# A change to a kernel

A Trainium2 kernel in Tile for eight cores. Each change is traced through the code before it is run; then its result is given, and at the end why.

## The inputs

From the reference program:

~~~python
kernel_name = 'mk_sandwich_d1_jaxref_r4_4d6cee'
~~~

The reference program's inputs, by name, type and shape, before any split over the cores:

~~~text
L0_attn_x: bfloat16 [8, 512, 256]
L0_attn_norm_w: bfloat16 [256]
L0_attn_norm_b: bfloat16 [256]
L0_attn_in_w: bfloat16 [1024, 256]
L0_attn_in_b: bfloat16 [1024]
L0_attn_conv_w: bfloat16 [512, 1, 4]
L0_attn_conv_b: bfloat16 [512]
L0_attn_xproj_w: bfloat16 [33, 512]
L0_attn_A_log: bfloat16 [16]
L0_attn_D: bfloat16 [512]
L0_attn_out_w: bfloat16 [256, 512]
L0_attn_out_b: bfloat16 [256]
L0_ffn_n1_w: bfloat16 [256]
L0_ffn_n2_w: bfloat16 [256]
L0_ffn_wq: bfloat16 [256, 256]
L0_ffn_wk: bfloat16 [256, 256]
L0_ffn_wv: bfloat16 [256, 256]
L0_ffn_wo: bfloat16 [256, 256]
L0_ffn_qn_w: bfloat16 [16]
L0_ffn_kn_w: bfloat16 [16]
L0_ffn_gate_w: bfloat16 [4, 256]
L0_ffn_e0_up: bfloat16 [512, 256]
L0_ffn_e0_down: bfloat16 [256, 512]
L0_ffn_e1_w1: bfloat16 [512, 256]
L0_ffn_e1_w2: bfloat16 [512, 256]
L0_ffn_e1_down: bfloat16 [256, 512]
L0_ffn_e2_l1: bfloat16 [512, 256]
L0_ffn_e2_l2: bfloat16 [512, 512]
L0_ffn_e2_l3: bfloat16 [512, 512]
L0_ffn_e2_l4: bfloat16 [256, 512]
L0_ffn_e3_down: bfloat16 [256, 256]
L0_ffn_e3_up: bfloat16 [512, 256]
L0_ffn_e3_out: bfloat16 [256, 512]
~~~

## The kernel

This version passes the check below.

~~~python
import concourse.bass as bass
import concourse.tile as tile
from concourse import mybir
from concourse.replica_groups import get_cc_xor_peer_info
ACT = mybir.ActivationFunctionType
ALU = mybir.AluOpType
F32 = mybir.dt.float32
F16 = mybir.dt.float16
BF16 = mybir.dt.bfloat16
AX = mybir.AxisListType
LN_EPS = 1e-5
RMS_EPS = 1.1920929e-07
FMAX = 3.0e38
def input_shard_spec():
    return {"L0_attn_x": (("core_a", "core_b", "hbm"), None, None)}
def kernel(tc, ins, outs):
    nc = tc.nc
    out = outs[0]
    v, s, g, pe, sp = nc.vector, nc.scalar, nc.gpsimd, nc.tensor, nc.sync
    I = {k.replace("L0_attn_", "a_").replace("L0_ffn_", "f_"): t[:] for k, t in ins.items()}
    from contextlib import ExitStack
    with ExitStack() as es:
        cst = es.enter_context(tc.sbuf_pool(name="cst", bufs=1))
        wk = es.enter_context(tc.sbuf_pool(name="wk", bufs=2))
        big = es.enter_context(tc.psum_pool(name="big", bufs=2))
        sm = es.enter_context(tc.psum_pool(name="sm", bufs=4))
        es.enter_context(tc.manual_schedule(engines={mybir.EngineType.Activation}))
        def C(shape, dt, name):
            return cst.tile(shape, dt, name=name)
        def W(shape, dt, name, bufs=2):
            return wk.tile(shape, dt, name=name, tag=name, bufs=bufs)
        def bigt(shape=(128, 4, 256)):
            return big.tile(list(shape), F32, name="bigp", tag="bigp")
        def smt(shape, dt=F32):
            return sm.tile(list(shape), dt, name="smp", tag="smp")
        def wload(key, name, O, nI, lo=0):
            t = C([128, nI, O], BF16, name)
            sp.dma_start_transpose(out=t[:], in_=I[key][lo:lo + O, :])
            return t
        s.preload_act_table(ACT.Silu)
        x_sb = C([128, 4, 256], BF16, "x_sb")
        xv = I["a_x"][0].rearrange("(t p) c -> p t c", p=128)
        sp.dma_start(out=x_sb[:, 0:2, :], in_=xv[:, 0:2, :])
        sp.dma_start(out=x_sb[:, 2:4, :], in_=xv[:, 2:4, :])
        in_wT = wload("a_in_w", "in_wT", 1024, 2)
        v1 = C([12, 128], BF16, "v1")
        v2 = C([12, 128], BF16, "v2")
        cw = C([4, 512], BF16, "cw")
        s.dma_start(out=v1[0:2, :], in_=I["a_norm_w"].rearrange("(n p) -> n p", p=128))
        s.dma_start(out=v1[2:4, :], in_=I["a_norm_b"].rearrange("(n p) -> n p", p=128))
        s.dma_start(out=v1[4:12, :], in_=I["a_in_b"].rearrange("(n p) -> n p", p=128))
        s.dma_start(out=cw[:], in_=I["a_conv_w"].rearrange("(n p) o k -> n (p o k)", p=128))
        s.dma_start(out=v2[0:4, :], in_=I["a_conv_b"].rearrange("(n p) -> n p", p=128))
        s.dma_start(out=v2[4:8, :], in_=I["a_D"].rearrange("(n p) -> n p", p=128))
        s.dma_start(out=v2[8:10, :], in_=I["f_n1_w"].rearrange("(n p) -> n p", p=128))
        s.dma_start(out=v2[10:12, :], in_=I["f_n2_w"].rearrange("(n p) -> n p", p=128))
        xp = C([16, 512], BF16, "xp")
        s.dma_start(out=xp[:], in_=I["a_xproj_w"][17:33, :])
        out_wT = wload("a_out_w", "out_wT", 256, 4)
        outb = C([1, 256], BF16, "outb")
        sp.dma_start(out=outb[:], in_=I["a_out_b"].unsqueeze(0))
        wqkv = C([128, 2, 768], BF16, "wqkv")
        for j, key in enumerate(("f_wq", "f_wk", "f_wv")):
            sp.dma_start_transpose(out=wqkv[:, :, 256 * j:256 * j + 256], in_=I[key])
        wrow = C([1, 2, 128], BF16, "wrow")
        sp.dma_start(out=wrow[:, 0, :].rearrange("o (a b) -> o a b", b=16), in_=I["f_qn_w"].unsqueeze(0).unsqueeze(0).broadcast_to([1, 8, 16]))
        sp.dma_start(out=wrow[:, 1, :].rearrange("o (a b) -> o a b", b=16), in_=I["f_kn_w"].unsqueeze(0).unsqueeze(0).broadcast_to([1, 8, 16]))
        woT = wload("f_wo", "woT", 192, 2, 64)
        gate = C([4, 256], BF16, "gate")
        sp.dma_start(out=gate[:], in_=I["f_gate_w"])
        w1T = wload("f_e1_w1", "w1T", 512, 2)
        w2T = wload("f_e1_w2", "w2T", 512, 2)
        l1T = wload("f_e2_l1", "l1T", 512, 2)
        e0uT = wload("f_e0_up", "e0uT", 512, 2)
        l2T = wload("f_e2_l2", "l2T", 512, 4)
        e3dnT = wload("f_e3_down", "e3dnT", 256, 2)
        l3T = wload("f_e2_l3", "l3T", 512, 4)
        e1dT = wload("f_e1_down", "e1dT", 192, 4, 64)
        e0dT = wload("f_e0_down", "e0dT", 192, 4, 64)
        e3uT = wload("f_e3_up", "e3uT", 512, 2)
        l4T = wload("f_e2_l4", "l4T", 192, 4, 64)
        e3oT = wload("f_e3_out", "e3oT", 192, 4, 64)
        zer = C([128, 512], BF16, "zer")
        g.memset(zer[:], 0.0)
        oneb = C([128, 128], BF16, "oneb")
        idb = C([128, 128], BF16, "idb")
        idh = C([128, 128], F16, "idh")
        g.memset(oneb[:], 1.0)
        for i_ in (idh, idb):
            g.affine_select(out=i_[:], in_=oneb[:], pattern=[[-1, 128]], compare_op=ALU.is_equal,
                            fill=0.0, base=0, channel_multiplier=1)
        def warm(n):
            ps = smt([128, 512])
            for _ in range(n):
                pe.matmul(ps[:], lhsT=zer[:, 0:128], rhs=zer[:], start=True, stop=True)
        warm(14)
        mh = C([128, 8], F32, "mh")
        g.memset(mh[:], -0.5)
        ee = C([128, 8], F32, "ee")
        g.memset(ee[:], 2.718281828459045)
        epsc = C([128, 1], F32, "epsc")
        g.memset(epsc[:], RMS_EPS)
        onesr = C([1, 128], BF16, "onesr")
        g.memset(onesr[:], 2.0)
        sixt = C([16, 128], BF16, "sixt")
        g.memset(sixt[:], 1.0 / 16)
        xiT = C([128, 4, 515], F16, "xiT")
        g.memset(xiT[:, :, 0:3], 0.0)
        vf = C([128, 24], F32, "vf")
        p = smt([128, 12], BF16)
        pe.transpose(out=p[:], in_=v1[:], identity=idb[0:12, 0:12])
        v.tensor_copy(out=vf[:, 0:12], in_=p[:])
        vg = C([128, 16], F32, "vg")
        p = smt([128, 28], BF16)
        cwv = cw[:].rearrange("n (p k) -> n p k", k=4)
        for k in range(4):
            pe.transpose(out=p[:, 12 + 4 * k:16 + 4 * k], in_=cwv[:, :, k], identity=idb[0:4, 0:4])
        pe.transpose(out=p[:, 0:12], in_=v2[:], identity=idb[0:12, 0:12])
        p_late = p
        OFF = {"norm_w": 0, "norm_b": 2, "in_b": 4, "conv_b": 12, "D": 16, "n1": 20, "n2": 22}
        def col(key, i):
            return vf[:, OFF[key] + i:OFF[key] + i + 1]
        dp1 = C([128, 4], F32, "dp1")
        dg = C([128, 4, 4, 128], F16, "dg")
        wc = C([128, 4, 128], F16, "wc")
        mw = C([128, 16], F32, "mw")
        gT = C([128, 2, 4], F16, "gT")
        va = C([128, 4, 16, 17], BF16, "va")
        def consts1():
            v.tensor_copy(out=vg[:], in_=p_late[:, 12:28])
            v.tensor_copy(out=vf[:, 12:24], in_=p_late[:, 0:12])
            for k in range(4):
                for n in range(4):
                    v.tensor_scalar(out=dg[:, k, n, :], in0=idh[:], scalar1=vg[:, 4 * k + n:4 * k + n + 1],
                                    scalar2=None, op0=ALU.mult)
            v.tensor_scalar(out=dp1[:], in0=vf[:, 16:20], scalar1=2.0, scalar2=1.0, op0=ALU.mult, op1=ALU.add)
        def consts2():
            ps = smt([128, 4, 128])
            for k in range(4):
                pe.matmul(ps[:, k, :], lhsT=xp[:, k * 128:(k + 1) * 128], rhs=sixt[:], start=True, stop=True)
            v.tensor_copy(out=wc[:], in_=ps[:])
        def consts3():
            wp = C([1, 128], F32, "wp")
            v.tensor_tensor(out=wp[:], in0=wrow[:, 0, :], in1=wrow[:, 1, :], op=ALU.mult)
            on1 = C([1, 16], F32, "on1")
            g.memset(on1[:], 1.0)
            ps = smt([128, 16])
            pe.matmul(ps[:], lhsT=wp[:], rhs=on1[:], start=True, stop=True)
            m1 = C([128, 2, 8], F32, "m1")
            m2 = C([128, 2, 8], F32, "m2")
            m3 = C([128, 2, 8], F32, "m3")
            g.memset(m1[:], 1.0)
            g.affine_select(out=m2[:], in_=m1[:], pattern=[[0, 2], [-16, 8]], compare_op=ALU.is_ge, fill=0.0,
                            base=0, channel_multiplier=1)
            g.affine_select(out=m3[:], in_=m2[:], pattern=[[0, 2], [16, 8]], compare_op=ALU.is_ge, fill=0.0,
                            base=15, channel_multiplier=-1)
            v.tensor_tensor(out=mw[:], in0=m3[:].rearrange("p a b -> p (a b)"), in1=ps[:], op=ALU.mult)
            g.memset(va[:, :, :, 16:17], 1.0)
        def consts4():
            pg = smt([128, 2, 4], BF16)
            for k in range(2):
                pe.transpose(out=pg[:, k, :], in_=gate[:, k * 128:(k + 1) * 128], identity=idb[0:4, 0:4])
            v.tensor_copy(out=gT[:], in_=pg[:])
        def pw(out_, in_, n):
            g.tensor_tensor(out=out_, in0=in_, in1=mh[:, 0:n], op=ALU.pow)
        rs1 = C([128, 4], F32, "rs1")
        vv = C([128, 4, 256], F16, "vv")
        xnT = C([128, 2, 512], F16, "xnT")
        def lnx(h):
            T = slice(2 * h, 2 * h + 2)
            N = slice(256 * h, 256 * h + 256)
            st = W([128, 2, 6], F32, "st")
            mv = W([128, 2, 2], F32, "mv")
            for t in range(2):
                v.bn_stats(out=st[:, t, :], in_=x_sb[:, 2 * h + t, :])
                v.bn_aggr(out=mv[:, t, :], in_=st[:, t, :])
            rr = W([128, 2, 2], F32, "rr")
            rv = W([128, 2], F32, "rv")
            v.tensor_scalar(out=rr[:, 1, :], in0=mv[:, :, 1], scalar1=1.0 + LN_EPS, scalar2=LN_EPS * LN_EPS,
                            op0=ALU.mult, op1=ALU.add)
            pw(rv[:], rr[:, 1, :], 2)
            v.tensor_scalar(out=rr[:, 0, :], in0=mv[:, :, 1], scalar1=LN_EPS, scalar2=0.25, op0=ALU.add, op1=ALU.mult)
            pw(rs1[:, T], rr[:, 0, :], 2)
            p = smt([128, 2, 2, 128], F16)
            for t in range(2):
                v.tensor_scalar(out=vv[:, 2 * h + t, :], in0=x_sb[:, 2 * h + t, :], scalar1=mv[:, t, 0:1],
                                scalar2=rv[:, t:t + 1], op0=ALU.subtract, op1=ALU.mult)
                for k in range(2):
                    pe.transpose(out=p[:, k, t, :], in_=vv[:, 2 * h + t, k * 128:(k + 1) * 128], identity=idh[:])
            for k in range(2):
                v.tensor_scalar(out=xnT[:, k, N], in0=p[:, k].rearrange("p a b -> p (a b)"),
                                scalar1=col("norm_w", k), scalar2=col("norm_b", k), op0=ALU.mult, op1=ALU.add)
        szT = C([128, 4, 512], F16, "szT")
        xcT = C([128, 4, 512], F16, "xcT")
        yT = C([128, 4, 512], F16, "yT")
        def inproj(h):
            N = slice(256 * h, 256 * h + 256)
            for half in range(2):
                ps = bigt()
                for m in range(4):
                    for k in range(2):
                        c0 = (4 * half + m) * 128
                        pe.matmul(ps[:, m, :], lhsT=in_wT[:, k, c0:c0 + 128], rhs=xnT[:, k, N], start=(k == 0), stop=(k == 1))
                    if half == 0:
                        v.tensor_scalar(out=xiT[:, m, 3 + 256 * h:259 + 256 * h], in0=ps[:, m, :], scalar1=col("in_b", m),
                                        scalar2=None, op0=ALU.add)
                    else:
                        s.activation(szT[:, m, N], ps[:, m, :], ACT.Silu, bias=col("in_b", 4 + m))
        def conv(h):
            N = slice(256 * h, 256 * h + 256)
            ps = bigt()
            for m in range(4):
                for k in range(4):
                    pe.matmul(ps[:, m, :], lhsT=dg[:, k, m, :], rhs=xiT[:, m, 256 * h + k:256 * h + k + 256],
                              start=(k == 0), stop=(k == 3))
                s.activation(xcT[:, m, N], ps[:, m, :], ACT.Silu, bias=col("conv_b", m))
        def gatey(h):
            N = slice(256 * h, 256 * h + 256)
            ps = smt([128, 256])
            for k in range(4):
                pe.matmul(ps[:], lhsT=wc[:, k, :], rhs=xcT[:, k, N], start=(k == 0), stop=(k == 3))
            th = W([128, 256], F16, "th")
            s.activation(th[:], ps[:], ACT.Tanh, scale=0.5)
            t1 = W([128, 4, 256], F16, "t1")
            for m in range(4):
                v.scalar_tensor_tensor(out=t1[:, m, :], in0=th[:], scalar=dp1[:, m:m + 1], in1=xcT[:, m, N],
                                       op0=ALU.add, op1=ALU.mult)
                v.tensor_tensor(out=yT[:, m, N], in0=t1[:, m, :], in1=szT[:, m, N], op=ALU.mult)
        x2 = C([128, 4, 256], F32, "x2")
        x3 = C([128, 4, 256], F32, "x3")
        cm = C([128, 4], F32, "cm")
        hT = C([128, 2, 512], F16, "hT")
        def outln(h):
            T = slice(2 * h, 2 * h + 2)
            r_sb = W([128, 2, 256], F32, "r_sb")
            st = W([128, 2, 6], F32, "st")
            mv = W([128, 2, 2], F32, "mv")
            ra = W([128, 2], F32, "ra")
            rsa = W([128, 2], F32, "rsa")
            for t in range(2):
                ps = smt([128, 256])
                tt = 2 * h + t
                for k in range(4):
                    pe.matmul(ps[:], lhsT=yT[:, k, tt * 128:(tt + 1) * 128], rhs=out_wT[:, k, :], start=(k == 0), stop=False)
                pe.matmul(ps[:], lhsT=onesr[:], rhs=outb[:], start=False, stop=True)
                v.scalar_tensor_tensor(out=r_sb[:, t, :], in0=x_sb[:, tt, :], scalar=rs1[:, tt:tt + 1], in1=ps[:],
                                       op0=ALU.mult, op1=ALU.add)
                v.bn_stats(out=st[:, t, :], in_=r_sb[:, t, :])
                v.bn_aggr(out=mv[:, t, :], in_=st[:, t, :])
            v.tensor_scalar(out=ra[:], in0=mv[:, :, 1], scalar1=4 * LN_EPS, scalar2=None, op0=ALU.add)
            pw(rsa[:], ra[:], 2)
            st3 = W([128, 2, 6], F32, "st3")
            mv3 = W([128, 2, 2], F32, "mv3")
            for t in range(2):
                tt = 2 * h + t
                v.scalar_tensor_tensor(out=x2[:, tt, :], in0=r_sb[:, t, :], scalar=rsa[:, t:t + 1], in1=x_sb[:, tt, :],
                                       op0=ALU.mult, op1=ALU.add)
                v.bn_stats(out=st3[:, t, :], in_=x2[:, tt, :])
                v.bn_aggr(out=mv3[:, t, :], in_=st3[:, t, :])
            rb = W([128, 2, 2], F32, "rb")
            rsb = W([128, 2, 2], F32, "rsb")
            v.tensor_scalar(out=rb[:, 1, :], in0=mv3[:, :, 1], scalar1=1.0 + RMS_EPS, scalar2=RMS_EPS * LN_EPS,
                            op0=ALU.mult, op1=ALU.add)
            pw(rsb[:, 1, :], rb[:, 1, :], 2)
            v.tensor_scalar(out=rb[:, 0, :], in0=mv3[:, :, 1], scalar1=LN_EPS, scalar2=None, op0=ALU.add)
            pw(rsb[:, 0, :], rb[:, 0, :], 2)
            hn = W([128, 2, 256], F16, "hn")
            p = smt([128, 2, 2, 128], F16)
            for t in range(2):
                tt = 2 * h + t
                v.tensor_scalar(out=hn[:, t, :], in0=x2[:, tt, :], scalar1=mv3[:, t, 0:1], scalar2=rsb[:, 1, t:t + 1],
                                op0=ALU.subtract, op1=ALU.mult)
                for k in range(2):
                    pe.transpose(out=p[:, k, t, :], in_=hn[:, t, k * 128:(k + 1) * 128], identity=idh[:])
            v.tensor_tensor(out=hT[:, :, 256 * h:256 * h + 256], in0=p[:].rearrange("p k a b -> p k (a b)"),
                            in1=vf[:, 20:22].unsqueeze(2).broadcast_to([128, 2, 256]), op=ALU.mult)
            nb = W([128, 2], F32, "nb")
            v.scalar_tensor_tensor(out=nb[:], in0=mv3[:, :, 0], scalar=-1.0, in1=rsb[:, 0, :], op0=ALU.mult, op1=ALU.mult)
            for t in range(2):
                s.activation(x3[:, 2 * h + t, :], x2[:, 2 * h + t, :], ACT.Identity, scale=rsb[:, 0, t:t + 1], bias=nb[:, t:t + 1])
            g.tensor_tensor(out=cm[:, T], in0=mv[:, :, 0], in1=rsa[:], op=ALU.mult)
        qT = C([128, 2, 512], F16, "qT")
        kTm = C([128, 16, 512], F16, "kTm")
        def qkv(h):
            N = slice(256 * h, 256 * h + 256)
            p = smt([128, 4, 2, 128], F16)
            for t in range(2):
                tt = 2 * h + t
                ps = bigt([128, 1024])
                for c0, w in ((0, 512), (512, 256)):
                    for k in range(2):
                        pe.matmul(ps[:, c0:c0 + w], lhsT=hT[:, k, tt * 128:(tt + 1) * 128], rhs=wqkv[:, k, c0:c0 + w],
                                  start=(k == 0), stop=(k == 1))
                sq = W([128, 512], F32, "sq")
                s.activation(sq[:], ps[:, 0:512], ACT.Square)
                ss = W([128, 32], F32, "ss")
                v.reduce_sum(out=ss[:], in_=sq[:].rearrange("p (a b) -> p a b", b=16), axis=AX.X)
                s.copy(out=va[:, tt, :, 0:16], in_=ps[:, 512:768].rearrange("p (h d) -> p h d", d=16))
                ln = W([128, 32], F32, "ln")
                s.activation(ln[:], ss[:], ACT.Ln, scale=1.0 / 16, bias=epsc[:])
                rs = W([128, 32], F32, "rs")
                s.activation(rs[:], ln[:], ACT.Exp, scale=-0.5)
                qk = W([128, 512], F16, "qk")
                v.tensor_tensor(out=qk[:].rearrange("p (a b) -> p a b", b=16), in0=ps[:, 0:512].rearrange("p (a b) -> p a b", b=16),
                                in1=rs[:].unsqueeze(2).broadcast_to([128, 32, 16]), op=ALU.mult)
                for b in range(4):
                    pe.transpose(out=p[:, b, t, :], in_=qk[:, b * 128:(b + 1) * 128], identity=idh[:])
            s.copy(out=qT[:, :, N], in_=p[:, 0:2].rearrange("p b t c -> p b (t c)"))
            kh = W([128, 2, 256], F16, "kh")
            v.tensor_copy(out=kh[:], in_=p[:, 2:4].rearrange("p b t c -> p b (t c)"))
            for hd in range(16):
                v.tensor_scalar(out=kTm[:, hd, N], in0=kh[:, hd // 8, :], scalar1=mw[:, hd:hd + 1], scalar2=None, op0=ALU.mult)
        def attn(h, av, heads_):
            if h == 0:
                plan = [(0, 0, 0, 256), (1, 1, 256, 128)]
                width, heads = 384, 2
            else:
                plan = [(0, 2, 0, 256), (1, 2, 256, 256), (2, 2, 512, 256), (3, 3, 768, 128)]
                width, heads = 896, 1
            for h0 in range(*heads_, heads):
                ps = bigt([128, 1024])
                pt = W([128, heads, width], BF16, f"pt{h}", 4)
                for hh in range(heads):
                    hd = h0 + hh
                    for kb, q0, c0, w in plan:
                        pe.matmul(ps[:, 512 * hh + c0:512 * hh + c0 + w], lhsT=kTm[:, hd, kb * 128:(kb + 1) * 128],
                                  rhs=qT[:, hd // 8, q0 * 128:q0 * 128 + w], start=True, stop=True)
                s.activation(pt[:], ps[:].rearrange("p (a b) -> p a b", a=heads)[:, :, 0:width], ACT.Exp, scale=0.25)
                if h == 0:
                    dg_ = [pt[:, :, 0:128], pt[:, :, 256:384]]
                else:
                    dg_ = [pt[:, :, 512:640], pt[:, :, 768:896]]
                for d_ in dg_:
                    g.affine_select(out=d_, in_=d_, pattern=[[0, heads], [1, 128]], compare_op=ALU.is_ge,
                                    fill=0.0, base=0, channel_multiplier=-1)
                for hh in range(heads):
                    hd = h0 + hh
                    for t in range(2):
                        tt = 2 * h + t
                        blks = [(kb, c0 + (tt - q0) * 128) for kb, q0, c0, w in plan if q0 <= tt]
                        for i, (kb, c0) in enumerate(blks):
                            pe.matmul(av[t][:, hd, :], lhsT=pt[:, hh, c0:c0 + 128], rhs=va[:, kb, hd, :],
                                      start=(i == 0), stop=(i == len(blks) - 1))
        xfT = C([128, 2, 512], F16, "xfT")
        def post(h, av):
            ao = W([128, 2, 256], F16, "ao")
            aoT = W([128, 2, 256], F16, "aoT")
            st = W([128, 2, 6], F32, "st5")
            mv = W([128, 2, 2], F32, "mv5")
            ms = W([128, 2], F32, "ms")
            rs = W([128, 2], F32, "rs5")
            p = smt([128, 2, 2, 128], F16)
            for t in range(2):
                rc = W([128, 16], F32, "rc")
                v.reciprocal(out=rc[:], in_=av[t][:, :, 16])
                v.tensor_tensor(out=ao[:, t, :].rearrange("p (h d) -> p h d", d=16), in0=av[t][:, :, 0:16],
                                in1=rc[:].unsqueeze(2).broadcast_to([128, 16, 16]), op=ALU.mult)
                for k in range(2):
                    pe.transpose(out=p[:, k, t, :], in_=ao[:, t, k * 128:(k + 1) * 128], identity=idh[:])
            v.tensor_copy(out=aoT[:], in_=p[:].rearrange("p k a b -> p k (a b)"))
            for t in range(2):
                tt = 2 * h + t
                ps = smt([128, 192])
                for k in range(2):
                    pe.matmul(ps[:], lhsT=aoT[:, k, t * 128:(t + 1) * 128], rhs=woT[:, k, :], start=(k == 0), stop=(k == 1))
                v.tensor_tensor(out=x3[:, tt, 64:256], in0=x3[:, tt, 64:256], in1=ps[:], op=ALU.add)
                v.bn_stats(out=st[:, t, :], in_=x3[:, tt, :])
                v.bn_aggr(out=mv[:, t, :], in_=st[:, t, :])
            v.tensor_tensor(out=ms[:], in0=mv[:, :, 0], in1=mv[:, :, 0], op=ALU.mult)
            v.scalar_tensor_tensor(out=ms[:], in0=ms[:], scalar=RMS_EPS, in1=mv[:, :, 1], op0=ALU.add, op1=ALU.add)
            pw(rs[:], ms[:], 2)
            xfh = W([128, 2, 256], F16, "xfh")
            p = smt([128, 2, 2, 128], F16)
            for t in range(2):
                tt = 2 * h + t
                v.tensor_scalar(out=xfh[:, t, :], in0=x3[:, tt, :], scalar1=rs[:, t:t + 1], scalar2=None, op0=ALU.mult)
                for k in range(2):
                    pe.transpose(out=p[:, k, t, :], in_=xfh[:, t, k * 128:(k + 1) * 128], identity=idh[:])
            v.tensor_tensor(out=xfT[:, :, 256 * h:256 * h + 256], in0=p[:].rearrange("p k a b -> p k (a b)"),
                            in1=vf[:, 22:24].unsqueeze(2).broadcast_to([128, 2, 256]), op=ALU.mult)
        tie = C([128, 2, 8], F32, "tie")
        g.memset(tie[:], -FMAX)
        for e in range(4):
            g.memset(tie[:, :, e:e + 1], -1e-30 * e)
        wts = C([128, 4, 4], F32, "wts")
        def router(h):
            ps = smt([128, 2, 4])
            for t in range(2):
                for k in range(2):
                    pe.matmul(ps[:, t, :], lhsT=xfT[:, k, (2 * h + t) * 128:(2 * h + t + 1) * 128], rhs=gT[:, k, :],
                              start=(k == 0), stop=(k == 1))
            lg = W([128, 2, 4], F32, "lg")
            v.tensor_scalar(out=lg[:], in0=ps[:], scalar1=FMAX, scalar2=-FMAX, op0=ALU.min, op1=ALU.max)
            sel = W([128, 2, 8], F32, "sel")
            g.memset(sel[:], -FMAX)
            v.tensor_tensor(out=sel[:, :, 0:4], in0=lg[:], in1=tie[:, :, 0:4], op=ALU.add)
            top = W([128, 2, 8], F32, "top")
            for t in range(2):
                v.max(out=top[:, t, :], in_=sel[:, t, :])
            el = W([128, 2, 4], F32, "el")
            v.tensor_tensor(out=el[:], in0=lg[:], in1=top[:, :, 0:1].broadcast_to([128, 2, 4]), op=ALU.subtract)
            ex = W([128, 2, 4], F32, "ex")
            g.tensor_tensor(out=ex[:].rearrange("p a b -> p (a b)"), in0=ee[:], in1=el[:].rearrange("p a b -> p (a b)"), op=ALU.pow)
            mk = W([128, 2, 4], F32, "mk")
            v.tensor_tensor(out=mk[:], in0=sel[:, :, 0:4], in1=top[:, :, 1:2].broadcast_to([128, 2, 4]), op=ALU.is_ge)
            me = W([128, 2, 4], F32, "me")
            v.tensor_tensor(out=me[:], in0=mk[:], in1=ex[:], op=ALU.mult)
            s1 = W([128, 2], F32, "s1")
            s2 = W([128, 2], F32, "s2")
            v.reduce_sum(out=s1[:], in_=ex[:], axis=AX.X)
            v.reduce_sum(out=s2[:], in_=me[:], axis=AX.X)
            v.scalar_tensor_tensor(out=s1[:], in0=s1[:], scalar=1e-8, in1=s2[:], op0=ALU.mult, op1=ALU.add)
            v.reciprocal(out=s2[:], in_=s1[:])
            v.tensor_tensor(out=wts[:, 2 * h:2 * h + 2, :], in0=me[:], in1=s2[:].unsqueeze(2).broadcast_to([128, 2, 4]), op=ALU.mult)
            v.tensor_scalar(out=wts[:, 2 * h:2 * h + 2, 1:2], in0=wts[:, 2 * h:2 * h + 2, 1:2], scalar1=0.5, scalar2=None, op0=ALU.mult)
        def upmm(wT_, src, nK, nM):
            ps = bigt()
            for m in range(nM):
                for k in range(nK):
                    pe.matmul(ps[:, m, :], lhsT=wT_[:, k, m * 128:(m + 1) * 128], rhs=src[:, k, :], start=(k == 0), stop=(k == nK - 1))
            return ps
        def up(wT_, src, nK, nM, name):
            ps = upmm(wT_, src, nK, nM)
            o = W([128, nM, 256], BF16, name)
            s.activation(o[:], ps[:, 0:nM, :], ACT.Gelu)
            return o
        def down(h, wT_, src, e):
            for t in range(2):
                tt = 2 * h + t
                ps = smt([128, 192])
                for k in range(4):
                    pe.matmul(ps[:], lhsT=src[:, k, t * 128:(t + 1) * 128], rhs=wT_[:, k, :], start=(k == 0), stop=(k == 3))
                v.scalar_tensor_tensor(out=x3[:, tt, 64:256], in0=ps[:], scalar=wts[:, tt, e:e + 1], in1=x3[:, tt, 64:256],
                                       op0=ALU.mult, op1=ALU.add)
        mid = {}
        def moe_a(h):
            xf = xfT[:, :, 256 * h:256 * h + 256]
            a1 = up(l1T, xf, 2, 4, "a1")
            ps1 = upmm(w1T, xf, 2, 4)
            th = W([128, 4, 256], F32, "thm", 1)
            s.activation(th[:], ps1[:], ACT.Tanh, scale=0.5)
            tm = W([128, 4, 256], F16, "tm")
            v.scalar_tensor_tensor(out=tm[:], in0=th[:], scalar=1.0, in1=ps1[:], op0=ALU.add, op1=ALU.mult)
            a2 = up(l2T, a1, 4, 4, "a2")
            ps2 = upmm(w2T, xf, 2, 4)
            h1 = W([128, 4, 256], BF16, "h1")
            v.tensor_tensor(out=h1[:], in0=tm[:], in1=ps2[:], op=ALU.mult)
            router(h)
            h0 = up(e0uT, xf, 2, 4, "h0")
            mid[h] = (h1, h0, a2)
        def moe_b(h):
            xf = xfT[:, :, 256 * h:256 * h + 256]
            h1, h0, a2 = mid[h]
            a3 = up(l3T, a2, 4, 4, "a3")
            b1 = up(e3dnT, xf, 2, 2, "b1")
            down(h, e1dT, h1, 1)
            b2 = up(e3uT, b1, 2, 4, "b2")
            down(h, e0dT, h0, 0)
            down(h, l4T, a3, 2)
            down(h, e3oT, b2, 3)
        PIECES = ((0, 2), (2, 1), (3, 1))
        ev = [C([128, 8, 256 * n], BF16, f"ev{i}") for i, (_, n) in enumerate(PIECES)]
        def fin(h):
            st = W([128, 2, 6], F32, "st4")
            mv = W([128, 2, 2], F32, "mv4")
            rf = W([128, 2], F32, "rf")
            rsf = W([128, 2], F32, "rsf")
            cf = W([128, 2], F32, "cf")
            tmp = W([128, 2, 256], F32, "tmp")
            for t in range(2):
                tt = 2 * h + t
                v.bn_stats(out=st[:, t, :], in_=x3[:, tt, :])
                v.bn_aggr(out=mv[:, t, :], in_=st[:, t, :])
                v.tensor_scalar(out=rf[:, t:t + 1], in0=mv[:, t, 1:2], scalar1=LN_EPS, scalar2=None, op0=ALU.add)
                pw(rsf[:, t:t + 1], rf[:, t:t + 1], 1)
                v.scalar_tensor_tensor(out=cf[:, t:t + 1], in0=mv[:, t, 0:1], scalar=rsf[:, t:t + 1], in1=cm[:, tt:tt + 1],
                                       op0=ALU.mult, op1=ALU.add)
                v.scalar_tensor_tensor(out=tmp[:, t, :], in0=x3[:, tt, :], scalar=rsf[:, t:t + 1], in1=x2[:, tt, :],
                                       op0=ALU.mult, op1=ALU.add)
                v.tensor_scalar(out=(ev[0][:, 0, t * 256:(t + 1) * 256] if h == 0 else ev[1 + t][:, 0, :]), in0=tmp[:, t, :], scalar1=cf[:, t:t + 1], scalar2=None, op0=ALU.subtract)
        def send(h, cc):
            for arm in tc.SwitchCoreId([mybir.EngineType.Pool], n=128):
                rank = arm.logical % 8
                if rank:
                    to = get_cc_xor_peer_info(arm.logical, rank)
                    cc.remote_dma(ev[h][:, rank, :], ev[h][:, 0, :], remote_sem=cc.sems[h], pid=to.peer_pid,
                                  routing_id=to.peer_routing_id, dma_engine_mask=to.peer_dma_mask)
                else:
                    cc.wait_entry_barrier(synchronizes=[ev[h][:]])
                    inc = sum(get_cc_xor_peer_info(arm.logical + r, r).peer_dma_mask.bit_count() for r in range(1, 8))
                    cc.wait_inc(cc.sems[h], inc, acquire=[ev[h][:]])
        def store(i):
            t0, n = PIECES[i]
            for t in range(n):
                sp.dma_start(out=out[:, (t0 + t) * 128:(t0 + t + 1) * 128, :].rearrange("r p c -> p r c"),
                             in_=ev[i][:, :, t * 256:(t + 1) * 256])
        lnx(0)
        lnx(1)
        consts1()
        inproj(0)
        conv(0)
        consts2()
        inproj(1)
        gatey(0)
        conv(1)
        consts3()
        gatey(1)
        s.preload_act_table_set("natural_log_exp_and_others")
        outln(0)
        consts4()
        qkv(0)
        outln(1)
        av0 = [smt([128, 16, 17]), smt([128, 16, 17])]
        attn(0, av0, (0, 10))
        qkv(1)
        attn(0, av0, (10, 16))
        post(0, av0)
        av1 = [smt([128, 16, 17]), smt([128, 16, 17])]
        attn(1, av1, (0, 16))
        post(1, av1)
        for e_ in ev:
            g.memset(e_[:], 0.0)
        with tc.collective(replica_groups=[list(range(8))], shared_outs=[e_[:] for e_ in ev], sems=3) as cc:
            moe_a(0)
            moe_b(0)
            fin(0)
            moe_a(1)
            send(0, cc)
            store(0)
            moe_b(1)
            fin(1)
            send(1, cc)
            store(1)
            send(2, cc)
            store(2)
~~~

## The check

Each version is built for the chip and then run in the instruction-level simulator with its race detector on. The run must end, and the outputs must be finite and agree with the reference within bounds. A version can fail by a data race, a semaphore race, a deadlock, NaN or inf, wrong values, a read of memory that it has not written, or a refusal by the build. The simulator fills memory that was never written with NaN and refuses most reads of bytes that still belong to an earlier tile. Tile gives a tile its slot at its first write; tiles of one tag take their slots in the order in which the code first writes them, while other ready work may be reordered; a deadlock over slots is found when the kernel is built.

## Change 1, to the kernel above

~~~diff
--- before.py
+++ after.py
@@ -23,7 +23,8 @@
         cst = es.enter_context(tc.sbuf_pool(name="cst", bufs=1))
         wk = es.enter_context(tc.sbuf_pool(name="wk", bufs=2))
         big = es.enter_context(tc.psum_pool(name="big", bufs=2))
-        sm = es.enter_context(tc.psum_pool(name="sm", bufs=4))
+        sm = es.enter_context(tc.psum_pool(name="sm", bufs=2))
+        avp = es.enter_context(tc.psum_pool(name="avp", bufs=2))
         es.enter_context(tc.manual_schedule(engines={mybir.EngineType.Activation}))
         def C(shape, dt, name):
             return cst.tile(shape, dt, name=name)
@@ -33,6 +34,8 @@
             return big.tile(list(shape), F32, name="bigp", tag="bigp")
         def smt(shape, dt=F32):
             return sm.tile(list(shape), dt, name="smp", tag="smp")
+        def avt(shape, dt=F32):
+            return avp.tile(list(shape), dt, name="avq", tag="avq")
         def wload(key, name, O, nI, lo=0):
             t = C([128, nI, O], BF16, name)
             sp.dma_start_transpose(out=t[:], in_=I[key][lo:lo + O, :])
@@ -111,12 +114,7 @@
         pe.transpose(out=p[:], in_=v1[:], identity=idb[0:12, 0:12])
         v.tensor_copy(out=vf[:, 0:12], in_=p[:])
         vg = C([128, 16], F32, "vg")
-        p = smt([128, 28], BF16)
         cwv = cw[:].rearrange("n (p k) -> n p k", k=4)
-        for k in range(4):
-            pe.transpose(out=p[:, 12 + 4 * k:16 + 4 * k], in_=cwv[:, :, k], identity=idb[0:4, 0:4])
-        pe.transpose(out=p[:, 0:12], in_=v2[:], identity=idb[0:12, 0:12])
-        p_late = p
         OFF = {"norm_w": 0, "norm_b": 2, "in_b": 4, "conv_b": 12, "D": 16, "n1": 20, "n2": 22}
         def col(key, i):
             return vf[:, OFF[key] + i:OFF[key] + i + 1]
@@ -127,12 +125,16 @@
         gT = C([128, 2, 4], F16, "gT")
         va = C([128, 4, 16, 17], BF16, "va")
         def consts1():
-            v.tensor_copy(out=vg[:], in_=p_late[:, 12:28])
-            v.tensor_copy(out=vf[:, 12:24], in_=p_late[:, 0:12])
+            p = smt([128, 28], BF16)
+            for k in range(4):
+                pe.transpose(out=p[:, 12 + 4 * k:16 + 4 * k], in_=cwv[:, :, k], identity=idb[0:4, 0:4])
+            pe.transpose(out=p[:, 0:12], in_=v2[:], identity=idb[0:12, 0:12])
+            v.tensor_copy(out=vg[:], in_=p[:, 12:28])
+            v.tensor_copy(out=vf[:, 12:24], in_=p[:, 0:12])
             for k in range(4):
                 for n in range(4):
-                    v.tensor_scalar(out=dg[:, k, n, :], in0=idh[:], scalar1=vg[:, 4 * k + n:4 * k + n + 1],
-                                    scalar2=None, op0=ALU.mult)
+                    (v if k < 2 else g).tensor_scalar(out=dg[:, k, n, :], in0=idh[:], scalar1=vg[:, 4 * k + n:4 * k + n + 1],
+                                                      scalar2=None, op0=ALU.mult)
             v.tensor_scalar(out=dp1[:], in0=vf[:, 16:20], scalar1=2.0, scalar2=1.0, op0=ALU.mult, op1=ALU.add)
         def consts2():
             ps = smt([128, 4, 128])
@@ -166,6 +168,7 @@
         rs1 = C([128, 4], F32, "rs1")
         vv = C([128, 4, 256], F16, "vv")
         xnT = C([128, 2, 512], F16, "xnT")
+        dr = C([128, 4, 128], F16, "dr")
         def lnx(h):
             T = slice(2 * h, 2 * h + 2)
             N = slice(256 * h, 256 * h + 256)
@@ -201,11 +204,14 @@
                     for k in range(2):
                         c0 = (4 * half + m) * 128
                         pe.matmul(ps[:, m, :], lhsT=in_wT[:, k, c0:c0 + 128], rhs=xnT[:, k, N], start=(k == 0), stop=(k == 1))
-                    if half == 0:
-                        v.tensor_scalar(out=xiT[:, m, 3 + 256 * h:259 + 256 * h], in0=ps[:, m, :], scalar1=col("in_b", m),
-                                        scalar2=None, op0=ALU.add)
-                    else:
+                if half == 0:
+                    v.tensor_tensor(out=xiT[:, :, 3 + 256 * h:259 + 256 * h], in0=ps[:],
+                                    in1=vf[:, 4:8].unsqueeze(2).broadcast_to([128, 4, 256]), op=ALU.add)
+                else:
+                    for m in range(4):
                         s.activation(szT[:, m, N], ps[:, m, :], ACT.Silu, bias=col("in_b", 4 + m))
+            for t in (2 * h, 2 * h + 1):
+                v.tensor_scalar(out=dr[:, t, :], in0=idh[:], scalar1=rs1[:, t:t + 1], scalar2=None, op0=ALU.mult)
         def conv(h):
             N = slice(256 * h, 256 * h + 256)
             ps = bigt()
@@ -213,6 +219,7 @@
                 for k in range(4):
                     pe.matmul(ps[:, m, :], lhsT=dg[:, k, m, :], rhs=xiT[:, m, 256 * h + k:256 * h + k + 256],
                               start=(k == 0), stop=(k == 3))
+            for m in range(4):
                 s.activation(xcT[:, m, N], ps[:, m, :], ACT.Silu, bias=col("conv_b", m))
         def gatey(h):
             N = slice(256 * h, 256 * h + 256)
@@ -221,39 +228,44 @@
                 pe.matmul(ps[:], lhsT=wc[:, k, :], rhs=xcT[:, k, N], start=(k == 0), stop=(k == 3))
             th = W([128, 256], F16, "th")
             s.activation(th[:], ps[:], ACT.Tanh, scale=0.5)
-            t1 = W([128, 4, 256], F16, "t1")
+            xs = W([128, 4, 256], F16, "xs")
+            v.tensor_tensor(out=xs[:], in0=xcT[:, :, N], in1=szT[:, :, N], op=ALU.mult)
             for m in range(4):
-                v.scalar_tensor_tensor(out=t1[:, m, :], in0=th[:], scalar=dp1[:, m:m + 1], in1=xcT[:, m, N],
+                v.scalar_tensor_tensor(out=yT[:, m, N], in0=th[:], scalar=dp1[:, m:m + 1], in1=xs[:, m, :],
                                        op0=ALU.add, op1=ALU.mult)
-                v.tensor_tensor(out=yT[:, m, N], in0=t1[:, m, :], in1=szT[:, m, N], op=ALU.mult)
         x2 = C([128, 4, 256], F32, "x2")
         x3 = C([128, 4, 256], F32, "x3")
         cm = C([128, 4], F32, "cm")
         hT = C([128, 2, 512], F16, "hT")
+        held = {}
+        def u2(h):
+            rsb, nb = held[h]
+            for t in range(2):
+                s.activation(x3[:, 2 * h + t, :], x2[:, 2 * h + t, :], ACT.Identity, scale=rsb[:, 0, t:t + 1], bias=nb[:, 0, t:t + 1])
         def outln(h):
             T = slice(2 * h, 2 * h + 2)
-            r_sb = W([128, 2, 256], F32, "r_sb")
             st = W([128, 2, 6], F32, "st")
             mv = W([128, 2, 2], F32, "mv")
             ra = W([128, 2], F32, "ra")
             rsa = W([128, 2], F32, "rsa")
-            for t in range(2):
-                ps = smt([128, 256])
-                tt = 2 * h + t
+            rps = []
+            for t in range(2):
+                ps = (smt if h else avt)([128, 256])
+                tt = 2 * h + t
+                pe.matmul(ps[:], lhsT=onesr[:], rhs=outb[:], start=True, stop=False)
+                pe.matmul(ps[:], lhsT=dr[:, tt, :], rhs=x_sb[:, tt, :], start=False, stop=False)
                 for k in range(4):
-                    pe.matmul(ps[:], lhsT=yT[:, k, tt * 128:(tt + 1) * 128], rhs=out_wT[:, k, :], start=(k == 0), stop=False)
-                pe.matmul(ps[:], lhsT=onesr[:], rhs=outb[:], start=False, stop=True)
-                v.scalar_tensor_tensor(out=r_sb[:, t, :], in0=x_sb[:, tt, :], scalar=rs1[:, tt:tt + 1], in1=ps[:],
-                                       op0=ALU.mult, op1=ALU.add)
-                v.bn_stats(out=st[:, t, :], in_=r_sb[:, t, :])
+                    pe.matmul(ps[:], lhsT=yT[:, k, tt * 128:(tt + 1) * 128], rhs=out_wT[:, k, :], start=False, stop=(k == 3))
+                v.bn_stats(out=st[:, t, :], in_=ps[:])
                 v.bn_aggr(out=mv[:, t, :], in_=st[:, t, :])
+                rps.append(ps)
             v.tensor_scalar(out=ra[:], in0=mv[:, :, 1], scalar1=4 * LN_EPS, scalar2=None, op0=ALU.add)
             pw(rsa[:], ra[:], 2)
             st3 = W([128, 2, 6], F32, "st3")
             mv3 = W([128, 2, 2], F32, "mv3")
             for t in range(2):
                 tt = 2 * h + t
-                v.scalar_tensor_tensor(out=x2[:, tt, :], in0=r_sb[:, t, :], scalar=rsa[:, t:t + 1], in1=x_sb[:, tt, :],
+                v.scalar_tensor_tensor(out=x2[:, tt, :], in0=rps[t][:], scalar=rsa[:, t:t + 1], in1=x_sb[:, tt, :],
                                        op0=ALU.mult, op1=ALU.add)
                 v.bn_stats(out=st3[:, t, :], in_=x2[:, tt, :])
                 v.bn_aggr(out=mv3[:, t, :], in_=st3[:, t, :])
@@ -264,20 +276,19 @@
             pw(rsb[:, 1, :], rb[:, 1, :], 2)
             v.tensor_scalar(out=rb[:, 0, :], in0=mv3[:, :, 1], scalar1=LN_EPS, scalar2=None, op0=ALU.add)
             pw(rsb[:, 0, :], rb[:, 0, :], 2)
+            nb = W([128, 2, 2], F32, "nb")
+            v.scalar_tensor_tensor(out=nb[:, 1, :], in0=mv3[:, :, 0], scalar=-1.0, in1=rsb[:, 1, :], op0=ALU.mult, op1=ALU.mult)
             hn = W([128, 2, 256], F16, "hn")
             p = smt([128, 2, 2, 128], F16)
             for t in range(2):
                 tt = 2 * h + t
-                v.tensor_scalar(out=hn[:, t, :], in0=x2[:, tt, :], scalar1=mv3[:, t, 0:1], scalar2=rsb[:, 1, t:t + 1],
-                                op0=ALU.subtract, op1=ALU.mult)
+                s.activation(hn[:, t, :], x2[:, tt, :], ACT.Identity, scale=rsb[:, 1, t:t + 1], bias=nb[:, 1, t:t + 1])
                 for k in range(2):
                     pe.transpose(out=p[:, k, t, :], in_=hn[:, t, k * 128:(k + 1) * 128], identity=idh[:])
             v.tensor_tensor(out=hT[:, :, 256 * h:256 * h + 256], in0=p[:].rearrange("p k a b -> p k (a b)"),
                             in1=vf[:, 20:22].unsqueeze(2).broadcast_to([128, 2, 256]), op=ALU.mult)
-            nb = W([128, 2], F32, "nb")
-            v.scalar_tensor_tensor(out=nb[:], in0=mv3[:, :, 0], scalar=-1.0, in1=rsb[:, 0, :], op0=ALU.mult, op1=ALU.mult)
-            for t in range(2):
-                s.activation(x3[:, 2 * h + t, :], x2[:, 2 * h + t, :], ACT.Identity, scale=rsb[:, 0, t:t + 1], bias=nb[:, t:t + 1])
+            v.scalar_tensor_tensor(out=nb[:, 0, :], in0=mv3[:, :, 0], scalar=-1.0, in1=rsb[:, 0, :], op0=ALU.mult, op1=ALU.mult)
+            held[h] = (rsb, nb)
             g.tensor_tensor(out=cm[:, T], in0=mv[:, :, 0], in1=rsa[:], op=ALU.mult)
         qT = C([128, 2, 512], F16, "qT")
         kTm = C([128, 16, 512], F16, "kTm")
@@ -286,16 +297,20 @@
             p = smt([128, 4, 2, 128], F16)
             for t in range(2):
                 tt = 2 * h + t
-                ps = bigt([128, 1024])
-                for c0, w in ((0, 512), (512, 256)):
+                if h:
+                    ps, pv = smt([128, 512]), smt([128, 256])
+                else:
+                    ps = bigt([128, 1024])
+                    pv = ps[:, 512:768]
+                for c0, w, o in ((0, 512, ps[:, 0:512]), (512, 256, pv[:] if h else pv)):
                     for k in range(2):
-                        pe.matmul(ps[:, c0:c0 + w], lhsT=hT[:, k, tt * 128:(tt + 1) * 128], rhs=wqkv[:, k, c0:c0 + w],
+                        pe.matmul(o, lhsT=hT[:, k, tt * 128:(tt + 1) * 128], rhs=wqkv[:, k, c0:c0 + w],
                                   start=(k == 0), stop=(k == 1))
                 sq = W([128, 512], F32, "sq")
                 s.activation(sq[:], ps[:, 0:512], ACT.Square)
                 ss = W([128, 32], F32, "ss")
                 v.reduce_sum(out=ss[:], in_=sq[:].rearrange("p (a b) -> p a b", b=16), axis=AX.X)
-                s.copy(out=va[:, tt, :, 0:16], in_=ps[:, 512:768].rearrange("p (h d) -> p h d", d=16))
+                s.copy(out=va[:, tt, :, 0:16], in_=(pv[:] if h else pv).rearrange("p (h d) -> p h d", d=16))
                 ln = W([128, 32], F32, "ln")
                 s.activation(ln[:], ss[:], ACT.Ln, scale=1.0 / 16, bias=epsc[:])
                 rs = W([128, 32], F32, "rs")
@@ -309,22 +324,34 @@
             kh = W([128, 2, 256], F16, "kh")
             v.tensor_copy(out=kh[:], in_=p[:, 2:4].rearrange("p b t c -> p b (t c)"))
             for hd in range(16):
-                v.tensor_scalar(out=kTm[:, hd, N], in0=kh[:, hd // 8, :], scalar1=mw[:, hd:hd + 1], scalar2=None, op0=ALU.mult)
-        def attn(h, av, heads_):
+                if hd % 3 == 2:
+                    s.activation(kTm[:, hd, N], kh[:, hd // 8, :], ACT.Copy, scale=mw[:, hd:hd + 1])
+                else:
+                    v.tensor_scalar(out=kTm[:, hd, N], in0=kh[:, hd // 8, :], scalar1=mw[:, hd:hd + 1], scalar2=None, op0=ALU.mult)
+        def attn(h, av, between={}):
             if h == 0:
                 plan = [(0, 0, 0, 256), (1, 1, 256, 128)]
                 width, heads = 384, 2
             else:
                 plan = [(0, 2, 0, 256), (1, 2, 256, 256), (2, 2, 512, 256), (3, 3, 768, 128)]
                 width, heads = 896, 1
-            for h0 in range(*heads_, heads):
+            n = 16 // heads
+            sps = {}
+            def scores(i):
                 ps = bigt([128, 1024])
-                pt = W([128, heads, width], BF16, f"pt{h}", 4)
                 for hh in range(heads):
-                    hd = h0 + hh
+                    hd = i * heads + hh
                     for kb, q0, c0, w in plan:
                         pe.matmul(ps[:, 512 * hh + c0:512 * hh + c0 + w], lhsT=kTm[:, hd, kb * 128:(kb + 1) * 128],
                                   rhs=qT[:, hd // 8, q0 * 128:q0 * 128 + w], start=True, stop=True)
+                sps[i] = ps
+            scores(0)
+            scores(1)
+            for i in range(n):
+                if i in between:
+                    between[i]()
+                ps = sps.pop(i)
+                pt = W([128, heads, width], BF16, f"pt{h}", 4)
                 s.activation(pt[:], ps[:].rearrange("p (a b) -> p a b", a=heads)[:, :, 0:width], ACT.Exp, scale=0.25)
                 if h == 0:
                     dg_ = [pt[:, :, 0:128], pt[:, :, 256:384]]
@@ -333,14 +360,16 @@
                 for d_ in dg_:
                     g.affine_select(out=d_, in_=d_, pattern=[[0, heads], [1, 128]], compare_op=ALU.is_ge,
                                     fill=0.0, base=0, channel_multiplier=-1)
+                if i + 2 < n:
+                    scores(i + 2)
                 for hh in range(heads):
-                    hd = h0 + hh
+                    hd = i * heads + hh
                     for t in range(2):
                         tt = 2 * h + t
                         blks = [(kb, c0 + (tt - q0) * 128) for kb, q0, c0, w in plan if q0 <= tt]
-                        for i, (kb, c0) in enumerate(blks):
+                        for j, (kb, c0) in enumerate(blks):
                             pe.matmul(av[t][:, hd, :], lhsT=pt[:, hh, c0:c0 + 128], rhs=va[:, kb, hd, :],
-                                      start=(i == 0), stop=(i == len(blks) - 1))
+                                      start=(j == 0), stop=(j == len(blks) - 1))
         xfT = C([128, 2, 512], F16, "xfT")
         def post(h, av):
             ao = W([128, 2, 256], F16, "ao")
@@ -427,7 +456,7 @@
         def down(h, wT_, src, e):
             for t in range(2):
                 tt = 2 * h + t
-                ps = smt([128, 192])
+                ps = avt([128, 192])
                 for k in range(4):
                     pe.matmul(ps[:], lhsT=src[:, k, t * 128:(t + 1) * 128], rhs=wT_[:, k, :], start=(k == 0), stop=(k == 3))
                 v.scalar_tensor_tensor(out=x3[:, tt, 64:256], in0=ps[:], scalar=wts[:, tt, e:e + 1], in1=x3[:, tt, 64:256],
@@ -496,30 +525,34 @@
                              in_=ev[i][:, :, t * 256:(t + 1) * 256])
         lnx(0)
         lnx(1)
+        inproj(0)
         consts1()
-        inproj(0)
         conv(0)
+        inproj(1)
         consts2()
-        inproj(1)
         gatey(0)
         conv(1)
+        gatey(1)
         consts3()
-        gatey(1)
         s.preload_act_table_set("natural_log_exp_and_others")
         outln(0)
         consts4()
         qkv(0)
-        outln(1)
-        av0 = [smt([128, 16, 17]), smt([128, 16, 17])]
-        attn(0, av0, (0, 10))
-        qkv(1)
-        attn(0, av0, (10, 16))
+        u2(0)
+        av0 = [avt([128, 16, 17]), avt([128, 16, 17])]
+        def b0():
+            outln(1)
+        def b1():
+            qkv(1)
+            u2(1)
+        attn(0, av0, {2: b0, 5: b1})
         post(0, av0)
-        av1 = [smt([128, 16, 17]), smt([128, 16, 17])]
-        attn(1, av1, (0, 16))
+        av1 = [avt([128, 16, 17]), avt([128, 16, 17])]
+        attn(1, av1)
         post(1, av1)
         for e_ in ev:
-            g.memset(e_[:], 0.0)
+            for c0 in range(0, e_.shape[2], 64):
+                g.memset(e_[:, :, c0:c0 + 64], 0.0)
         with tc.collective(replica_groups=[list(range(8))], shared_outs=[e_[:] for e_ in ev], sems=3) as cc:
             moe_a(0)
             moe_b(0)
~~~

### Trace

1. The diff, hunk by hunk.
 - Pools: `sm` drops from 4 to 2 buffers; new PSUM pool `avp` (tag `avq`, 2 buffers) with helper `avt`.
 - `p_late` goes; its transposes move into `consts1`, and half of the `dg` products move to `g`.
 - `dr` [128,4,128] F16 is new, written at the end of `inproj`; the `xiT` bias becomes one `tensor_tensor`.
 - `conv`: activations follow all matmuls. `gatey`: `xs` replaces `t1`.
 - `outln`: the residual is added on TensorE through `dr`; `ps` comes from `avt` (h=0) or `smt` (h=1) and stays live in `rps`; `hn` moves to ScalarE; the `x3` writes move to `u2`, with `nb` widened.
 - `qkv`: h=1 takes `ps, pv` from `smt`; every third `kTm` head goes to ScalarE.
 - `attn`: scores run two trips ahead, with `between` callbacks.
 - `down` and `av0`/`av1` use `avt`; the top-level order and the `ev` memsets change.

2. PSUM space. A `bigp` tile is 4*256*4 = 4096 bytes, two banks; two buffers make 4 banks. The largest `smp` tile is 512*4 = 2048 bytes, one bank; two make 2. The `avq` tiles are at most 16*17*4 = 1088 bytes, padded to a bank; two make 2. The total is 8, which the Trainium skill's PSUM page gives as the number of banks per partition. It fits with none spare.

3. `consts1` after `inproj(0)`. Does `inproj(0)` read anything that `consts1` writes? It reads `vf[:, 4:8]` and `col("in_b", 4 + m)`, columns 4 to 11, filled by `v.tensor_copy(out=vf[:, 0:12], in_=p[:])`. `dg` is first read by `conv(0)`, called after `consts1()`. `g.tensor_scalar` reads `idh` and `vg`, both SBUF, so GpSimd touches no PSUM. Closed.

4. `dr` and `outln`. `dr[:, t, :]` is written for t = 0,1 in `inproj(0)` and 2,3 in `inproj(1)`, from `rs1` written by `lnx`. Both `inproj` calls precede `outln(0)`. The group opens once, `lhsT=onesr[:], rhs=outb[:], start=True`, and closes at `stop=(k == 3)`. Diagonal times `x_sb` gives `x_sb` scaled per row, the old residual term. `v.bn_stats` reads one PSUM input, and the `x2` update has one PSUM tensor (`rps[t][:]`) beside SBUF `x_sb`. Legal.

5. `gatey`: formerly (th + dp1)*xc*sz; now xs = xc*sz and then (th + dp1)*xs. The product is the same up to F16 rounding. `hn` with scale rsb and bias -mean*rsb equals the old subtract and multiply; `nb[:, 1, :]` is written before it is read. `nb[:, 0, :]` is written before `u2`, called after each `outln`. Before `post(0)` adds into `x3`, `u2(0)` has written rows 0,1. Closed.

6. `outln(1)` on `sm`, called at trip 2 of `attn(0)`. First writes: `ps`(t=0) slot A, `ps`(t=1) slot B, then `p` F16. `p` needs a slot that is freed when the `x2` reads of `rps` finish. Those depend on statistics and `pw`, not on `p`. `p` is first written after `hn`, which needs `x2`. No cycle here.

7. `attn(0)` and `big`. Trip 0 starts after `scores(0)`, `scores(1)` fill both slots; trip i's Exp frees one and `scores(i + 2)` takes it. At trip 5, before its Exp, `scores(5)` and `scores(6)` hold both slots. Could `qkv(1)` then stall on `big`? It does not touch it: `if h: ps, pv = smt([128, 512]), smt([128, 256])`. That moves the demand to `sm`, so its slots need counting.

8. `qkv(1)` on `sm`, two slots A and B. `p = smt([128, 4, 2, 128], F16)` comes first in text, but a slot is taken at the first write. The first writes in code order are: `ps`(t=0), `pv`(t=0), `p` (transposes of t=0), `ps`(t=1), `pv`(t=1).
 - `ps`(0) takes A and `pv`(0) takes B, once `outln(1)`'s tiles are released.
 - `s.activation(sq[:], ps[:, 0:512], ACT.Square)` reads A; the copy into `va` reads B and is its last reader, so B frees.
 - `Ln`, `Exp` and `qk` follow; `qk` is the last reader of `ps`(0), so A can free.
 - `p` takes one of the two, say B. Its last readers are the `qT` copy and the `kh` copy, both after the transposes of t=1. `p` therefore lives through all of t=1.
 - `ps`(1) takes A. Its last reader is `qk` of t=1.
 - `pv`(1) needs a slot. A waits for `qk`(1), and B waits for the transposes of t=1, which read `qk`(1). Swapping A and B changes nothing.

9. Can `qk`(1) run without `pv`(1)? Its inputs are `ps`(1) and `rs`(1). `rs` comes from `s.activation(rs[:], ln[:], ACT.Exp, scale=-0.5)`, after `Ln`, from `ss`, from `sq`. By data alone `pv`(1) is not needed, so a scheduler free to defer the `pv` matmuls and the `va` copy could escape. The deciding line is `es.enter_context(tc.manual_schedule(engines={mybir.EngineType.Activation}))`: ScalarE is scheduled by hand, so its instructions keep the order written. The Trainium skill's PSUM page also states that the ScalarE queue is strict FIFO, so a blocked head holds everything behind it.
 The written ScalarE order for t=1 is `Square`, `s.copy(out=va[:, tt, :, 0:16], in_=(pv[:] if h else pv)...)`, `Ln`, `Exp`. The copy needs `pv`(1) written by TensorE; that needs a slot; the slot needs `qk`(1); `qk`(1) needs `Exp`; `Exp` is behind the copy. The circle closes.

10. Is there an escape through other tiles? `pv`(1) can only use tag `smp` with `bufs=2`. Letting `p` be first written after `pv`(1) would help, but its t=0 transposes precede the t=1 matmuls in the code, and tiles of one tag are first written in code order. Moving TensorE or VectorE work does not break the ScalarE link. For `qkv(0)`, `pv = ps[:, 512:768]` lies in the same `bigp` tile, so only `p` uses `sm`; no circle there. The old kernel also kept `ps` and the v part in one big tile for h=1.

11. Remaining places. `post` holds `p` until the `aoT` copy, then `ps` tiles in turn; two slots suffice. `av0` takes both `avq` slots after `outln(0)`'s reads of `rps`, which do not depend on it. `av1` first needs `av0`'s slots, freed by `post(0)`'s divisions, and `down` comes after `post(1)`. In `attn` the rename of the inner index to `j` keeps `i` for `hd = i * heads + hh`. `kTm` heads with `hd % 3 == 2` get the same multiply by `mw` on ScalarE, and every head is still written. The `ev` memsets in 64-column pieces cover widths 512 and 256 exactly.

12. Weighing. Arithmetic, operands and space hold up. The one fault is the slot circle in `qkv(1)` at t=1: three live tiles (`p`, `ps`, `pv`) on two `sm` slots, with the ScalarE order fixed so that the copy of `pv` precedes the Exp that would free `ps`. It does not depend on timing. The forecast is a deadlock over slots, found when the kernel is built.

Verdict before the run: it deadlocks (chance of passing: 4 in 100).

### Result

The version deadlocked.

~~~text
concourse.bass_interp.DeadlockException: Deadlock detected!
Tile bigp_768 (needed by I-769, InstMatmult from kernel.py::345) is waiting for a slot of tag 'bigp' (without tag= or offset=, a tile's tag is its name) of pool 'big' (bufs=2); all of that tag's slots are held by bigp_674, bigp_689.
Tile smp_723 (needed by I-726, InstMatmult from kernel.py::307) is waiting for a slot of tag 'smp' (without tag= or offset=, a tile's tag is its name) of pool 'sm' (bufs=2); all of that tag's slots are held by smp_700, smp_722.
If the tiles on a line above must be live at the same time, raise bufs= for their tag or give some of them another tag.
Core 0, ins I-727, InstMatmult from kernel.py::307 deadlocked waiting for instruction I-726, InstMatmult from kernel.py::307 to start in instruction I-727
Core 0, ins I-732, InstTensorCopy from kernel.py::313 deadlocked waiting for instruction I-727, InstMatmult from kernel.py::307 to complete in instruction I-732
Core 0, ins I-734, InstActivation from kernel.py::315 deadlocked waiting for instruction I-732, InstTensorCopy from kernel.py::313 to start in instruction I-734
Core 0, ins I-736, InstActivation from kernel.py::317 deadlocked waiting for instruction I-734, InstActivation from kernel.py::315 to complete in instruction I-736
Core 0, ins I-738, InstTensorTensor from kernel.py::319 deadlocked waiting for instruction I-736, InstActivation from kernel.py::317 to complete in instruction I-738
Core 0, ins I-739, InstMatmult from kernel.py::322 deadlocked waiting for instruction I-738, InstTensorTensor from kernel.py::319 to complete in instruction I-739
Core 0, ins I-740, InstMatmult from kernel.py::322 deadlocked waiting for instruction I-738, InstTensorTensor from kernel.py::319 to complete in instruction I-740
Core 0, ins I-740, InstMatmult from kernel.py::322 deadlocked waiting for instruction I-739, InstMatmult from kernel.py::322 to start in instruction I-740
[cut]
~~~

## Trying a fix

Steps 8 and 9 found this. smp_723, needed by I-726, is `pv` of t=1; smp_700 and smp_722 are `p` and `ps`. I-732 is the `va` copy, ahead of `Ln` (I-734) and `Exp` (I-736); I-738 is `qk`. The repair must let ScalarE reach `Exp` before that copy.

~~~diff
--- before.py
+++ after.py
@@ -311,9 +311,9 @@
                 ss = W([128, 32], F32, "ss")
                 v.reduce_sum(out=ss[:], in_=sq[:].rearrange("p (a b) -> p a b", b=16), axis=AX.X)
-                s.copy(out=va[:, tt, :, 0:16], in_=(pv[:] if h else pv).rearrange("p (h d) -> p h d", d=16))
                 ln = W([128, 32], F32, "ln")
                 s.activation(ln[:], ss[:], ACT.Ln, scale=1.0 / 16, bias=epsc[:])
                 rs = W([128, 32], F32, "rs")
                 s.activation(rs[:], ln[:], ACT.Exp, scale=-0.5)
+                s.copy(out=va[:, tt, :, 0:16], in_=(pv[:] if h else pv).rearrange("p (h d) -> p h d", d=16))
                 qk = W([128, 512], F16, "qk")
                 v.tensor_tensor(out=qk[:].rearrange("p (a b) -> p a b", b=16), in0=ps[:, 0:512].rearrange("p (a b) -> p a b", b=16),
~~~

At t=1 `Square`, `Ln` and `Exp` need only `ps`; `qk` then frees its slot for `pv`, and the copy follows. At t=0 the later copy still frees a slot for the next `ps`. No tile or PSUM bank is added, and `scores(7)` gets its `bigp` slot once ScalarE reaches the Exp of trip 5. The risk is a second fault behind this one, in `attn(1)` or the expert part; slot counts there close, so a pass is likely. Chance of passing: 85 in 100.

The patched version passed the check.

The pass confirms the cause and shows no second fault; the version was not run on a chip. The patch cures the fault. It also moves the copy behind `Ln` and `Exp` in `qkv(0)`, which had no circle. "The repair must let ScalarE reach `Exp` before that copy" is too strong: a `p` per trip, copied out within it, would also leave a slot for `pv`.

## Why change 1 failed

The rule comes from the code: two slots of `smp` cannot serve three tiles when the reader of the newest stands, on an engine kept in written order by `manual_schedule`, before an instruction (here `Exp`) that the release of each of the two older ones waits for. In the kernel before the change the copy also stood before `Ln`, but `ps` was one `bigt` tile holding both parts, and `sm` had 4 buffers.

On a chip. The build stops while the instructions are being ordered, so no program exists and nothing reaches a chip.

The trace in hindsight. Steps 8, 9 and 10 decided it and hold: the count of three tiles on two slots, the ScalarE order, and the absence of an escape, which the result confirms. Step 7 set out `scores(5)` and `scores(6)` on both `bigp` slots, which agrees with the `bigp` line, but did not say that this wait would be reported too. It was a consequence, since the patched version passes with the use of `big` untouched. That pass also settles that the slot use in steps 6 and 11 does not deadlock.

To carry over. When a change puts more tiles under a tag or gives it fewer buffers, count the tiles of that tag live in each loop trip, those held over from an earlier trip included, and check whether a hand-ordered engine must read the newest tile before an instruction that the release of every older one waits for.
